# A change to a kernel

A Trainium2 kernel in raw Bass. Each change is traced through the code before it is run; then its result is given, and at the end why.

## The inputs

The reference program's inputs, by name, type and shape:

~~~text
x: float32 [4, 256, 128]
ctx_1024: float32 [4, 1601, 128]
fside_BxSxS2_0: float32 [4, 256, 1601]
mask_Bx1x1xS2_ff0: float32 [4, 1, 1, 1601]
L0_attn_Wqkv: float32 [384, 128]
L0_attn_Wo: float32 [128, 128]
L0_xattn_Wq: float32 [4, 128, 16, 64]
L0_xattn_Wk: float32 [4, 128, 16, 64]
L0_xattn_Wv: float32 [4, 128, 16, 64]
L0_xattn_Wo: float32 [4, 16, 64, 128]
L0_xattn_Wth: float32 [4, 1, 32]
L0_xattn_bth: float32 [4, 32]
L0_xattn_Wto: float32 [4, 32, 1]
L0_xattn_bto: float32 [4, 1]
L0_xattn_Wf1: float32 [4, 128, 512]
L0_xattn_bf1: float32 [4, 512]
L0_xattn_Wf2: float32 [4, 512, 128]
L0_xattn_bf2: float32 [4, 128]
L0_ffn_Wg: float32 [8, 128]
L0_ffn_W1: float32 [8, 256, 128]
L0_ffn_W2: float32 [8, 128, 256]
L0_ffn_W3: float32 [8, 256, 128]
~~~

## The kernel

This version passes the check below. Parts that the changes do not touch are left out, as marked.

~~~python
from contextlib import ExitStack
import concourse.bass as bass
from concourse import mybir
F32 = mybir.dt.float32
F32R = mybir.dt.float32r
ALU = mybir.AluOpType
ACT = mybir.ActivationFunctionType
P = 128
B, S, D, T = 4, 256, 128, 1601
FT = S // P
L, HEADS, HD, HID = 4, 16, 64, 32
STEPS = L * B
PAIRS = HEADS // 2
UNITS = HEADS * FT
TT = -(-T // P)
LAST = T - (TT - 1) * P
TE = T + T % 2
TG = 4
WIDE = 400
CUT = 3 * WIDE
HALVES = ((0, 800), (800, T))
FILT, FB = 512, 4
SH, SHD, GH = 16, 8, 4
SG = SH // GH
E, EH, CAP = 8, 256, 128
TOK = B * S
TILES = TOK // P
BIG = 3.0e38
FIRST = ("XN1", "XN2", "H0", "H1", "Y")
GROUPS = STEPS * PAIRS
def bank6_slots(G):
    s, p = divmod(G, PAIRS)
    slots = [[], [], [], []]
    if s >= 1 and p in (2, 3):
        slots[0].append(("XN2" if p == 2 else "H1", s - 1))
        slots[2].append(("H0" if p == 2 else "Y", s - 1))
    if p == 6 and s < STEPS - 1:
        slots[2].append(("XN1", s + 1))
    if G >= 1:
        slots[1].append(("PVb", G - 1))
        slots[2].append(("O", G - 1))
    slots[3].append(("PVa", G))
    return slots
def bank7_slots(G):
    if G == GROUPS - 1:
        return [[("V2", G)], [], [], []]
    return [[("V2", G)], [("QK", G + 1)], [("V0", G + 1)], [("V1", G + 1)]]
DRAIN6 = [("PVb", GROUPS - 1), ("O", GROUPS - 1)] + [(name, STEPS - 1) for name in ("XN2", "H0", "H1", "Y")]
ALL6 = [("XN1", 0)] + [t for G in range(GROUPS) for slot in bank6_slots(G) for t in slot] + DRAIN6
ALL7 = [("V0", 0), ("V1", 0), ("QK", 0)] + [t for G in range(GROUPS) for slot in bank7_slots(G) for t in slot]
SIX = {task: i for i, task in enumerate(ALL6)}
SEVEN = {task: i for i, task in enumerate(ALL7)}
assert len(SIX) == len(ALL6) and len(SEVEN) == len(ALL7)
BY_DMA = 1
CHAINED = HID + 1
CHAINED_FIRST = HID
CHUNKS = B * SG
assert 2 * CHUNKS == L * PAIRS
LINE_PAIR = 3
TINY = 1e-20
FIRST_BATCH = 0
HBANKS = (4, 6, 0, 2)
NORMS = 2
def every_pair(emit):
    for G in range(GROUPS):
        emit(G // PAIRS, G % PAIRS, G)
def groups_turned(s, u):
    return (s * UNITS + u) * 4 - 3
def weights_row(G):
    return G // PAIRS // B * PAIRS + G % PAIRS
def build(nc, d):
    with ExitStack() as ctx:
        def sb(name, shape):
            return ctx.enter_context(nc.sbuf_tensor(name, shape, F32))
        def sem(name):
            return ctx.enter_context(nc.semaphore(name))
        psum = ctx.enter_context(nc.psum_tensor("banks", [P, 8, 512], F32))
        ident = sb("ident", [P, P])
        half = sb("half", [P, 8])
        TERMS = STEPS * HID
        knot = sb("knot", [P, TERMS])
        neg_knot = sb("neg_knot", [P, TERMS])
        slope = sb("slope", [P, TERMS])
        line = sb("line", [P, STEPS])
        level = sb("level", [P, STEPS])
        nbto = sb("nbto", [P, STEPS])
        nbto_dma = sb("nbto_dma", [P, 1])
        xs = sb("xs", [P, B, FT, D])
        dist = sb("dist", [P, 2, FT, T])
        maskb = sb("maskb", [P, T])
        relu = sb("relu", [P, 2, FT, T])
        sums = sb("sums", [P, 2, FT, T])
        ctxT = sb("ctxT", [P, 2, 2, TE])
        ctxT_in = sb("ctxT_in", [P, T])
# ... lines 95 to 100 left out
        wf2 = sb("wf2", [P, FB, D])
        bf1 = sb("bf1", [P, FB])
        bf2 = sb("bf2", [P, D])
        xcur = sb("xcur", [P, FT, D])
        xmid = sb("xmid", [P, FT, D])
        xn = sb("xn", [P, FT, D])
        xnT = sb("xnT", [P, 2, S])
        product = sb("product", [P, 4, P])
        qk_sb = sb("qk_sb", [P, 2, 2, 2, S])
        nmA = sb("nmA", [P, 4])
        nm = sb("nm", [P, 4])
        rsum = sb("rsum", [P, 2, 4])
        rinv = sb("rinv", [P, 4])
        outT = sb("outT", [P, FT, P])
        hT = sb("hT", [P, FB, S])
        bn = sb("bn", [P, TILES, 6])
        mv = sb("mv", [P, TILES, 2])
        vv = sb("vv", [P, TILES])
        sd = sb("sd", [P, TILES])
        rs = sb("rs", [P, TILES])
        def sems(*names):
            return [sem(n) for n in names]
        (made, coef_set, begun, x_back, wo_zero) = sems("made", "coef_set", "begun", "x_back", "wo_zero")
        added = sems("added0", "added1")
        (multiplied, product_copied, product_st) = sems("multiplied", "product_copied", "product_st")
        wqk_ld = sems("wqk_ld0", "wqk_ld1")
        (six, six_copied, seven, seven_copied) = sems("six", "six_copied", "seven", "seven_copied")
        (const_ld, coef_ld, x_ld, xT_ld, out_st) = sems("const_ld", "coef_ld", "x_ld", "xT_ld", "out_st")
        (dist_ld, gate_ld, sa_ri, mo_n, carried) = sems("dist_ld", "gate_ld", "sa_ri", "mo_n", "carried")
        w_ld = sems("w_ld0", "w_ld1")
        wo_ld = sems("wo_ld0", "wo_ld1")
        (mask_ld, ctxT_ld, ffn_ld) = sems("mask_ld", "ctxT_ld", "ffn_ld")
        (ctxT_high, ctxT_split, qk_high, x_kept) = sems("ctxT_high", "ctxT_split", "qk_high", "x_kept")
        exp_ld = sems("expert_ld0", "expert_ld1")
        w2_ld = sem("w2_ld")
        (half_set, nmask_done, dve_chain, var_ready, std_ready, x_written,
         xn_done) = sems("half_set", "nmask_done", "dve_chain", "var_ready",
                         "std_ready", "x_written", "xn_done")
        (scores, scored, exped, turned, turn_copied, rinv_done,
         relu_done, term_done) = sems("scores", "scored", "exped", "turned", "turn_copied",
                                      "rinv_done", "relu_done", "term_done")
        (sa_qkv, sa_rope, sa_turned, sa_qm, sa_scores, sa_scored, sa_exp, sa_pT, sa_pTc,
         sa_pv, sa_on, sa_oT, sa_oTc, sa_y) = sems(
            "sa_qkv", "sa_rope", "sa_turned", "sa_qm", "sa_scores", "sa_scored", "sa_exp", "sa_pT",
            "sa_pTc", "sa_pv", "sa_on", "sa_oT", "sa_oTc", "sa_y")
        sa_added = sem("sa_added")
        (mo_x, mo_xT, mo_xTc, mo_sc, mo_scc, mo_max, mo_e, mo_w, mo_wT, mo_h, mo_sil, mo_g, mo_y,
         mo_acc, out_ready) = sems(
            "mo_x", "mo_xT", "mo_xTc", "mo_sc", "mo_scc", "mo_max", "mo_e", "mo_w", "mo_wT", "mo_h",
            "mo_sil", "mo_g", "mo_y", "mo_acc", "out_ready")
        kept = nc.dram_tensor("kept", (P, TOK), F32).ap()
        products = nc.dram_tensor("products", (L * PAIRS, P, 2, P), F32).ap()
        cos = wf1[:, :].rearrange("p (a b) -> p a b", a=FT)
        sin = wf2[:, :, :].rearrange("p f d -> p (f d)").rearrange("p (a b) -> p a b", a=FT)
        flatH = hT[:, :, :].rearrange("p a b -> p (a b)")
        wqkvT, cmask, sa_xT = flatH[:, 0:3 * D], flatH[:, 3 * D:6 * D], flatH[:, 6 * D:8 * D]
        woT = outT[:, 0, :]
        hmask = sb("hmask", [P, SH])
        flatT = probT[:, :, :, :].rearrange("p a b c -> p (a b c)")
        flatV = value[:, :, :, :].rearrange("p i a b -> p (i a b)")
        qkr = flatT[:, 0:512].rearrange("p (a b) -> p a b", a=2)
        rot1 = flatT[:, 512:1024].rearrange("p (a b) -> p a b", a=2)
        rot2 = flatT[:, 1024:1536].rearrange("p (a b) -> p a b", a=2)
        qkT = flatT[:, 1536:2048].rearrange("p (a b) -> p a b", a=2)
        o_sa = flatT[:, 2048:2304].rearrange("p (a b) -> p a b", a=2)
        oT_sa = flatT[:, 2304:2560]
        v_sa = flatT[:, 2560:3072].rearrange("p (i a b) -> p i a b", i=2, a=FT)
        wqk = flatV[:, 2304:3328].rearrange("p (i r a c) -> p i r a c", i=2, r=2, a=2)
        qm = flatV[:, 0:2048].rearrange("p (i a b) -> p i a b", i=2, a=GH)
        s_sa = prob[:, :, 0:1536].rearrange("p i (a b) -> p i a b", a=GH)
        pT_sa = sums[:, 1, 0, 0:1536].rearrange("p (a b) -> p a b", a=GH)
        nm_sa = sb("nm_sa", [P, 2, 2, GH])
        rs_sa = sb("rs_sa", [P, 2, 2, GH])
        ri_sa = sb("ri_sa", [P, 2, GH])
        x_sa = hT[:, :, :].rearrange("p a b -> p (a b)")
        flatD1 = dist[:, 1].rearrange("p a b -> p (a b)")
        w_in, b_in, c_in, w_neg, w_abs, w_tmp = (flatD1[:, i * TERMS:(i + 1) * TERMS] for i in range(6))
        by_step = lambda x: x.rearrange("p (s j) -> p s j", j=HID)
        flatR = relu[:, :, :, :].rearrange("p a b c -> p (a b c)")
        flatD = dist[:, :, :, :].rearrange("p a b c -> p (a b c)")
        x2T = flatR[:, 0:TOK]
        sil = flatR[:, TOK:2 * TOK].rearrange("p (a b) -> p a b", a=2)
        x2 = flatD[:, 0:TOK].rearrange("p (a b) -> p a b", a=TILES)
        yout = x2
        acc = flatD[:, TOK:2 * TOK].rearrange("p (a b) -> p a b", a=TILES)
        w13 = flatD[:, 2 * TOK:2 * TOK + 4 * EH].rearrange("p (a b) -> p a b", a=2)
        wgT = flatD[:, 3 * TOK:3 * TOK + E]
        w2 = flatD[:, 4 * TOK:4 * TOK + E * EH].rearrange("p (a b) -> p a b", a=E)
        flatN = sums[:, 0].rearrange("p a b -> p (a b)")
        flatC = sums[:, 1].rearrange("p a b -> p (a b)")
        flatP = prob[:, :, :].rearrange("p a b -> p (a b)")
        rooms = ((flatR, 2, 6), (flatP, 0, 3), (flatT, 0, 3), (flatV, 0, 3), (flatC, 0, 3))
        gat = [room[:, i * TOK:(i + 1) * TOK] for room, lo, hi in rooms for i in range(lo, hi)]
        sc8 = flatN[0:E, 0:TOK]
        work = flatN[0:E, TOK:2 * TOK]
        ex8 = flatN[0:E, 2 * TOK:3 * TOK]
# ... lines 197 to 204 left out
        def tiles_of(g):
            return range(4 * g, min(4 * g + 4, TT))
        def rows_of(t):
            return P if t < TT - 1 else LAST
        block = ctx.enter_context(nc.Block())
        def apart(eng):
            eng.sem_inc(carried, 1)
        @block.sync
        def _(sp):
            sp.sem_inc(scored, 2)
            sp.sem_inc(turn_copied, 2)
            sp.sem_inc(term_done, 2)
            sp.sem_inc(sa_added, 1)
            for dst, name in ((wqkvT, "wqkvT"), (ident[:], "ident"), (cos, "cos"), (sin, "sin"), (hmask[:], "hmask"),
                              (cmask, "cmask"), (woT, "woT")):
# ... lines 220 to 222 left out
            for dst, name in ((w_in, "wth"), (b_in, "bth"), (c_in, "wto"), (nbto[:], "bto")):
                sp.dma_start(dst, d[name].to_broadcast(dst.shape)).then_inc(coef_ld, 16)
            sp.dma_start(dist[:, 0], f_tiles[0]).then_inc(dist_ld, 16)
            sp.dma_start(maskb[:], d["mask"][0].to_broadcast([P, T])).then_inc(mask_ld, 16)
            sp.dma_start(xs[:], x_tiles).then_inc(x_ld, 16)
            def load_wo(half, row):
                for h in range(2):
                    k = slice(h * HD, (h + 1) * HD)
                    sp.dma_start(wo[k, half, h, :], d["wo"][row, k]).then_inc(wo_ld[half], 16)
            sp.wait_ge(wo_zero, 1)
            for p in range(2):
                sp.dma_start(wpair[:, p, 2], d["wv"][p]).then_inc(w_ld[p], 16)
                load_wo(p, p)
            def load_ctxT(s):
                sp.dma_start(ctxT_in[:], d["ctxT"][s % B]).then_inc(ctxT_ld, 16)
            def load_ffn(s):
                layer = s // B % L
                for dst, name in ((wf1, "wf1"), (wf2, "wf2"), (bf1, "bf1")):
                    sp.dma_start(dst[:], d[name][layer]).then_inc(ffn_ld, 16)
                sp.dma_start(bf2[:], d["bf2"][layer].to_broadcast([P, D])).then_inc(ffn_ld, 16)
            def pair(s, p, G):
                if G + 2 < GROUPS:
                    sp.wait_ge(turned, 1 if G == 0 else groups_turned(s, 4 * p) + 4)
                    sp.wait_ge(seven, SEVEN["V2", G] + 1)
                    sp.dma_start(wpair[:, p % 2, 0:2], products[weights_row(G + 2)]).then_inc(w_ld[p % 2], 16)
                    sp.dma_start(wpair[:, p % 2, 2], d["wv"][weights_row(G + 2)]).then_inc(w_ld[p % 2], 16)
                if p == PAIRS - 1 and s < STEPS - 1:
                    sp.wait_ge(ctxT_split, s + 1)
                    load_ctxT(s + 1)
                elif p == 4 and s < STEPS - 2:
                    sp.wait_ge(made, HID * (s + 1) + 1)
                    sp.wait_ge(relu_done, HID * (s + 1))
                    sp.dma_start(dist[:, s % 2], f_tiles[(s + 2) % B]).then_inc(dist_ld, 16)
                elif p == 1 and s < STEPS - 2:
                    sp.wait_ge(term_done, HID * (s + 1) + 3)
                    for i in range(2):
                        sp.wait_ge(added[i], 16 * (CHAINED_FIRST + s * CHAINED + 1))
                    sp.dma_start(maskb[:], d["mask"][(s + 2) % B].to_broadcast([P, T])).then_inc(mask_ld, 16)
                elif p == 5 and s % B == 0 and s > 0:
                    sp.wait_ge(x_written, B + s)
                    load_ffn(s)
                if G == 1:
                    sp.wait_ge(x_written, B)
                    sp.dma_start(kept, xs[:].rearrange("p b t d -> p (b t d)")).then_inc(x_kept, 16)
                if 1 <= G < GROUPS - 1:
                    sp.wait_ge(six, SIX["O", G - 1] + 1)
                    load_wo((p + 1) % 2, weights_row(G + 1))
            load_ctxT(0)
            sp.wait_ge(nmask_done, 1)
            sp.dma_start(maskb[:], d["mask"][1].to_broadcast([P, T])).then_inc(mask_ld, 16)
            sp.wait_ge(dist_ld, 16)
            sp.dma_start(dist[:, 1], f_tiles[1]).then_inc(dist_ld, 16)
            def store_products(i):
                sp.wait_ge(product_copied, i + 1)
                sp.dma_start(products[2 * i:2 * i + 2].rearrange("r p a c -> p r a c"),
                             product[:].rearrange("p (r a) c -> p r a c", r=2)).then_inc(product_st, 16)
# ... lines 279 to 310 left out
            sp.wait_ge(ctxT_ld, 16 * STEPS)
            sp.wait_ge(ffn_ld, 16 * 4 * L)
            for ld in w_ld:
                sp.wait_ge(ld, 32 * GROUPS // 2)
            for ld in wo_ld:
                sp.wait_ge(ld, 32 * GROUPS // 2)
            sp.wait_ge(mask_ld, 16 * STEPS)
        @block.gpsimd
        def _(pool):
            nc.gpsimd.memset(ctxT[:, :, :, T:TE], 0.0)
            nc.gpsimd.memset(wo[:], 0.0).then_inc(wo_zero, 1)
            nc.gpsimd.memset(half[:], 0.5).then_inc(half_set, 1)
            pool.wait_ge(half_set, 1)
            def root(n, width):
                pool.wait_ge(var_ready, n + 1)
                nc.gpsimd.tensor_tensor(sd[:, 0:width], vv[:, 0:width], half[:, 0:width], ALU.pow
                                        ).then_inc(std_ready, 1)
            def add(n, parity, buf):
                for i, (lo, hi) in enumerate(HALVES):
                    if n > 0:
                        pool.wait_ge(added[i], 16 * n)
                    nc.gpsimd.dma_start(sums[:, parity, BY_DMA, lo:hi], buf[:, lo:hi], accum_op=ALU.add
                                        ).then_inc(added[i], 16)
            def sa_terms():
                for n in range(HID):
                    b, i = divmod(n, 2 * SG)
                    if b == B - 1 and i == 2:
                        root(B - 1, FT)
                    pool.wait_ge(made, n + 1)
                    add(n, 0, relu[:, n % 2, BY_DMA])
                    if b < B - 1 and i == 2 * SG - 1:
                        root(b, FT)
            def pair(s, p, G):
                if p == 1:
                    root(B + NORMS * s, FT)
                if s == STEPS - 1:
                    return
                if p == 6:
                    root(B + NORMS * s + 1, FT)
                for k in range(4):
                    u = 4 * p + k
                    if u == 0:
                        pool.wait_ge(begun, s + 1)
                        pool.wait_ge(nmask_done, s + 2)
                        add(CHAINED_FIRST + s * CHAINED, (s + 1) % 2, maskb)
                    pool.wait_ge(made, (s + 1) * HID + u + 1)
                    add(CHAINED_FIRST + s * CHAINED + u + 1, (s + 1) % 2, relu[:, u % 2, BY_DMA])
            sa_terms()
            every_pair(pair)
            root(B + NORMS * STEPS - 1, FT)
            for n in range(3):
                root(B + NORMS * STEPS + n, TILES)
        @block.tensor
        def _(pe):
            mat = nc.tensor.matmul
            def turn(out, in_, k=P):
                return nc.tensor.transpose(out, in_, ident[0:k, 0:k])
            pe.wait_ge(const_ld, 16 * 7)
            def sa_project(b):
                pe.wait_ge(xT_ld, 16 * (b + 1))
                if b is not FIRST_BATCH:
                    pe.wait_ge(sa_scored, 2 * GH * SG * b)
                for ft in range(FT):
                    mat(psum[:, ft, 0:3 * D], sa_xT[:, ft * P:(ft + 1) * P], wqkvT, start=True, stop=True
                        ).then_inc(sa_qkv, 1)
            def sa_turn(b):
                pe.wait_ge(sa_rope, b + 1)
                for a in range(2):
                    for ft in range(FT):
                        last = turn(psum[:, 2, (2 * a + ft) * P:(2 * a + ft + 1) * P], qkr[:, ft, a * D:(a + 1) * D])
                last.then_inc(sa_turned, 1)
            def sa_head_scores(b, g):
                for h in range(GH):
                    pe.wait_ge(sa_qm, GH * (b * SG + g) + h + 1)
                    mat(psum[:, h, 0:P], qm[:, g % 2, h, 0:P], qkT[:, 1, 0:P], start=True, stop=True)
                    mat(psum[:, h, P:3 * P], qm[:, g % 2, h, P:2 * P], qkT[:, 1, :], start=True, stop=True
                        ).then_inc(sa_scores, 1)
            def sa_turn_group(b, g):
                group = b * SG + g
                for h in range(GH):
                    pe.wait_ge(sa_exp, GH * group + h + 1)
                    for c in range(3):
                        i = 3 * h + c
                        last = turn(psum[:, 4 + i // 4, i % 4 * P:(i % 4 + 1) * P], s_sa[:, g % 2, h, c * P:(c + 1) * P])
                        if i % 4 == 3:
                            last.then_inc(sa_pT, 1)
            def sa_outputs(b, g):
# ... lines 398 to 400 left out
                if g == 0:
                    pe.wait_ge(sa_added, b + 1)
                else:
                    pe.wait_ge(sa_on, group)
                for h in range(GH):
# ... lines 406 to 411 left out
            def multiply_weights(i):
                pe.wait_ge(wqk_ld[i % 2], 16 * (i // 2 + 1))
                for r in range(2):
                    for h in range(2):
                        k = slice(h * HD, (h + 1) * HD)
                        last = mat(psum[:, 4 + h, r * P:(r + 1) * P], wqk[k, i % 2, r, 0, :], wqk[k, i % 2, r, 1, :],
                                   start=True, stop=True)
                last.then_inc(multiplied, 1)
            def sa_batch(b, more):
                for g in range(SG):
                    if b + g > 0:
                        pe.wait_ge(product_copied, b * SG + g)
                    sa_turn_group(b, g)
                    if g < SG - 1:
                        sa_head_scores(b, g + 1)
                    elif more:
                        sa_project(b + 1)
                    else:
                        pe.wait_ge(sa_scored, 2 * GH * SG * B)
                        bank6(("XN1", 0), 0)
                        bank7(("V0", 0), 1)
                        bank7(("V1", 0), 2)
                    sa_outputs(b, g)
                if more:
                    sa_turn(b + 1)
                    sa_head_scores(b + 1, 0)
                pe.wait_ge(sa_on, (b + 1) * SG)
                for ft in range(FT):
                    last = turn(psum[:, 6, ft * P:(ft + 1) * P], o_sa[:, ft, :])
                last.then_inc(sa_oT, 1)
                if not more:
                    bank7(("QK", 0), 0)
                pe.wait_ge(sa_oTc, b + 1)
                for ft in range(FT):
                    last = mat(psum[:, 7, ft * P:(ft + 1) * P], oT_sa[:, ft * P:(ft + 1) * P], woT,
                               start=True, stop=True)
                last.then_inc(sa_y, 1)
            def weights_there(G):
                pe.wait_ge(w_ld[G % 2], 32 * (G // 2 + 1))
            def bank6(task, bank=6):
# ... lines 452 to 455 left out
                if name in ("XN1", "XN2"):
                    pe.wait_ge(xn_done, max(NORMS * at, 1) if name == "XN1" else min(NORMS * at + 3, NORMS * STEPS))
                    for ft in range(FT):
                        last = turn(ps[:, ft * P:(ft + 1) * P], xn[:, ft, :])
# ... lines 460 to 464 left out
                elif name == "Y":
                    for ft in range(FT):
                        for f in range(FB):
                            last = mat(ps[:, ft * P:(ft + 1) * P], hT[:, f, ft * P:(ft + 1) * P], wf2[:, f, :],
                                       start=(f == 0), stop=(f == FB - 1))
                else:
                    if name == "H0":
                        pe.wait_ge(ffn_ld, 16 * 4 * (at // B + 1))
# ... lines 473 to 477 left out
            def bank7(task, bank=7):
# ... lines 479 to 482 left out
                if name == "QK":
                    weights_there(at)
                    pe.wait_ge(six_copied, SIX["XN1", at // PAIRS] + 1)
                    for h in range(2):
                        last = mat(ps[:, h * S:(h + 1) * S], wpair[:, at % 2, h, :], xnT[:, 0], start=True, stop=True)
                else:
                    if name == "V0":
                        weights_there(at)
# ... lines 491 to 506 left out
            def last_value(p):
                return mat(psum[0:LAST, 5, P:2 * P], ctxT_in[:, T - LAST:T], wpair[:, p % 2, 2, :], start=True, stop=True)
# ... lines 509 to 532 left out
            def pair(s, p, G):
                for k in range(4):
                    u = 4 * p + k
                    tasks6, tasks7 = bank6_slots(G)[k], bank7_slots(G)[k]
                    mains = [task for task in tasks6 if task[0] not in FIRST]
                    for task in tasks6:
                        if task[0] in FIRST:
                            bank6(task)
                    if p == 0 and k == 0:
                        pe.wait_ge(ctxT_split, s + 1)
                    if k == 0:
                        pe.wait_ge(seven_copied, SEVEN["QK", G] + 1)
                    unit_scores(s, u, k, p % 2)
                    turns = G > 0 or k > 0
                    by_halves = mains and mains[0][0][0:2] == "PV"
                    if by_halves:
                        both_pv(mains[0], groups_turned(s, u - 1))
                    if turns:
                        unit_turn(s, u, (0, 1), p, k)
                    else:
                        pe.wait_ge(turn_copied, 1)
                        pe.wait_ge(product_copied, CHUNKS)
                        last_value(p).then_inc(turned, 1)
                    if not by_halves:
                        for task in mains:
                            bank6(task)
                    if G == 0 and k == 0:
                        pe.wait_ge(sa_added, B + 1)
                    for task in tasks7:
                        bank7(task)
                    if turns:
                        unit_turn(s, u, (2, 3), p, k)
# ... lines 565 to 618 left out
        def _(act):
            fun = nc.scalar.activation
            def at(n):
                return slice(n, n + 1) if isinstance(n, int) else bass.ds(n, 1)
            def bias_relu(n, buf, slot, tiles=slice(0, FT)):
                act.wait_ge(term_done, n + 1)
                fun(relu[:, buf, tiles], slot[:, tiles], ACT.Relu, bias=neg_knot[:, at(n)]
                    ).then_inc(relu_done, 1)
            def sa_exps(b, g):
                for h in range(GH):
                    for a in range(2):
                        act.wait_ge(sa_scored, 2 * GH * (b * SG + g) + 2 * h + a + 1)
                        part = s_sa[:, g % 2, h, 0:P] if a == 0 else s_sa[:, g % 2, h, P:3 * P]
                        last = fun(part, part, ACT.Exp, scale=-1.0, bias=nm_sa[:, g % 2, a, h:h + 1],
                                   accum_out=rs_sa[:, g % 2, a, h:h + 1])
                    last.then_inc(sa_exp, 1)
            def sa_batch(b, more):
                for g in range(SG):
                    group = b * SG + g
                    flat_pT = pT_sa.rearrange("p a b -> p (a b)")
                    for j in range(3):
                        act.wait_ge(sa_pT, 3 * group + j + 1)
                        fun(flat_pT[:, j * 4 * P:(j + 1) * 4 * P], psum[:, 4 + j, :], ACT.Copy).then_inc(sa_pTc, 1)
                    if g < SG - 1:
                        sa_exps(b, g + 1)
                    elif not more:
                        value_copy("V0", 0, 1)
                        value_copy("V1", 0, 2)
                    act.wait_ge(multiplied, group + 1)
                    if group > 0:
                        act.wait_ge(product_st, 16 * group)
                    fun(product[:].rearrange("p (r h) c -> p h r c", h=2),
                        psum[:, 4:6, 0:2 * P].rearrange("p h (r c) -> p h r c", r=2), ACT.Copy, scale=-float(HD) ** -0.5
                        ).then_inc(product_copied, 1)
                    last = g == SG - 1 and not more
                    if not last:
                        bias_relu(2 * (group + 1), 0, dist[:, 0], slice(0, 1))
                    if g == SG - 1 and more:
                        sa_exps(b + 1, 0)
                    if not last:
                        bias_relu(2 * (group + 1) + 1, 1, dist[:, 0], slice(0, 1))
            def unit_exp(s, u, k, parity):
                n = s * UNITS + u
                act.wait_ge(scored, 2 * n + 4)
                fun(prob[:, k % 2, :], prob[:, k % 2, :], ACT.Exp, scale=-1.0, bias=nm[:, k:k + 1],
                    accum_out=rsum[:, parity, k:k + 1]).then_inc(exped, 1)
            def last_value_copy(p):
                return fun(value[0:LAST, p % 2, TT - 1, :], psum[0:LAST, 5, P:2 * P], ACT.Copy)
# ... lines 667 to 676 left out
            def value_copy(name, G, bank=7):
                act.wait_ge(seven, SEVEN[name, G] + 1)
                ts = tiles_of(int(name[1]))
                fun(value[:, G % 2, ts[0]:ts[-1] + 1, :], psum[:, bank, :].rearrange("p (t q) -> p t q", q=P), ACT.Copy
                    ).then_inc(seven_copied, 1)
            def split_high(s, parity):
                act.wait_ge(ctxT_ld, 16 * (s + 1))
                fun(ctxT[:, parity, 0, 0:T].bitcast(F32R), ctxT_in[:], ACT.Copy).then_inc(ctxT_high, 1)
            def pair(s, p, G):
                if p == 0 and s < STEPS - 1:
                    act.wait_ge(dist_ld, 16 * (s + 2))
                for k in range(4):
                    u = 4 * p + k
                    if k == 0 and G > 0:
                        value_copy("V1", G)
                    elif k == 1:
                        value_copy("V2", G)
                    elif k == 3 and G < GROUPS - 1:
                        value_copy("V0", G + 1)
                    turns = G > 0 or k > 0
                    if s < STEPS - 1:
                        bias_relu((s + 1) * HID + u, k % 2, dist[:, (s + 1) % 2], slice(0, 1))
                    if turns:
                        unit_copy(s, u, (0, 1), p, k)
                    else:
                        act.wait_ge(turned, 1)
                        last_value_copy(p).then_inc(turn_copied, 1)
                    if p == PAIRS - 1 and k == 2 and s < STEPS - 1:
                        split_high(s + 1, (s + 1) % 2)
                    unit_exp(s, u, k, p % 2)
                    if turns:
                        unit_copy(s, u, (2, 3), p, k)
            sa_exps(FIRST_BATCH, 0)
            act.wait_ge(coef_set, 1)
            act.wait_ge(dist_ld, 16)
            for i in range(2):
                bias_relu(i, i, dist[:, 0], slice(0, 1))
            act.wait_ge(half_set, 1)
            split_high(0, 0)
# ... lines 716 to 727 left out
        def _(dve):
            v = nc.vector
            chain = {"base": 0, "n": 0}
            def link(ins):
                chain["n"] += 1
                ins.then_inc(dve_chain, 1)
                dve.wait_ge(dve_chain, chain["base"] + chain["n"])
            def norm_stats(src, width, before):
                for t in range(width):
                    last = v.bn_stats(bn[:, t, :], src(t))
                link(last)
                apart(dve)
                for t in range(width):
                    last = v.bn_aggr(mv[:, t, :], bn[:, t, :])
                link(last)
                v.tensor_scalar(vv[:, 0:width], mv[:, 0:width, 1], before, None, ALU.add).then_inc(var_ready, 1)
            def norm_rest(n, src, width, after, out, done):
                dve.wait_ge(std_ready, n + 1)
                link(v.tensor_scalar(rs[:, 0:width], sd[:, 0:width], after, None, ALU.add))
                link(v.reciprocal(rs[:, 0:width], rs[:, 0:width]))
                for t in range(width):
                    last = v.tensor_scalar(out(t), src(t), mv[:, t, 0:1], rs[:, t:t + 1], ALU.subtract, ALU.mult)
                last.then_inc(done, 1)
            def norm(n, src, width, before, after, out, done):
                norm_stats(src, width, before)
                norm_rest(n, src, width, after, out, done)
            def at(n):
                return slice(n, n + 1) if isinstance(n, int) else bass.ds(n, 1)
            def bias_term(n, buf, first, tiles=range(FT), half=0):
                dve.wait_ge(relu_done, n + 1)
                dve.wait_ge(term_done, n + 2)
                for ft in tiles:
                    start = maskb[:, :] if first else sums[:, half, ft, :]
                    last = v.scalar_tensor_tensor(out=sums[:, half, ft, :], in0=relu[:, buf, ft, :],
                                                  scalar=slope[:, at(n)], in1=start, op0=ALU.mult, op1=ALU.add)
                last.then_inc(term_done, 1)
            def make_term(n, buf, slot):
                v.tensor_scalar(relu[:, buf, BY_DMA, :], slot[:, BY_DMA], knot[:, at(n)], slope[:, at(n)],
                                ALU.max, ALU.mult).then_inc(made, 1)
            def begin_sum(n, slot):
                v.tensor_scalar(sums[:, n % 2, BY_DMA, :], slot[:, BY_DMA], line[:, at(n)], level[:, at(n)],
                                ALU.mult, ALU.add).then_inc(begun, 1)
            def add_line(n, ft, slot):
                return v.scalar_tensor_tensor(out=sums[:, n % 2, ft, :], in0=slot[:, ft], scalar=line[:, at(n)],
                                              in1=sums[:, n % 2, ft, :], op0=ALU.mult, op1=ALU.add)
            def split_low(s, parity):
                high, low = ctxT[:, parity, 0, 0:T], ctxT[:, parity, 1, 0:T]
                dve.wait_ge(ctxT_high, s + 1)
                v.tensor_tensor(low.bitcast(F32R), ctxT_in[:], high, ALU.subtract).then_inc(ctxT_split, 1)
            def coefficients():
                dve.wait_ge(coef_ld, 16 * 4)
                v.tensor_scalar(w_neg, w_in, 0.0, None, ALU.is_lt)
                link(v.scalar_tensor_tensor(out=w_abs, in0=w_in, scalar=-1.0, in1=w_in, op0=ALU.mult, op1=ALU.max))
                link(v.tensor_scalar(w_abs, w_abs, TINY, None, ALU.max))
                v.tensor_scalar(w_tmp, w_neg, 2.0, -1.0, ALU.mult, ALU.add)
                v.scalar_tensor_tensor(out=slope[:], in0=c_in, scalar=-1.0, in1=w_abs, op0=ALU.mult, op1=ALU.mult)
                link(v.reciprocal(knot[:], w_abs))
                link(v.tensor_tensor(knot[:], knot[:], b_in, ALU.mult))
                v.scalar_tensor_tensor(out=w_neg, in0=c_in, scalar=-1.0, in1=w_neg, op0=ALU.mult, op1=ALU.mult)
                link(v.tensor_tensor(knot[:], knot[:], w_tmp, ALU.mult))
                v.tensor_tensor(w_in, w_in, w_neg, ALU.mult)
                v.tensor_tensor(b_in, b_in, w_neg, ALU.mult)
                link(v.tensor_tensor(w_tmp, knot[:], slope[:], ALU.mult))
                v.tensor_scalar(neg_knot[:], knot[:], -1.0, None, ALU.mult).then_inc(coef_set, 1)
                v.tensor_reduce(line[:], by_step(w_in), mybir.AxisListType.X, ALU.add)
                v.tensor_reduce(level[:], by_step(w_tmp), mybir.AxisListType.X, ALU.add)
                link(v.tensor_reduce(w_abs[:, 0:STEPS], by_step(b_in), mybir.AxisListType.X, ALU.add))
                v.tensor_scalar(level[:], level[:], -1.0, None, ALU.mult)
                link(v.scalar_tensor_tensor(out=nbto[:], in0=nbto[:], scalar=-1.0, in1=w_abs[:, 0:STEPS],
                                            op0=ALU.mult, op1=ALU.add))
                dve.wait_ge(mask_ld, 16)
                link(v.tensor_tensor(nbto_dma[:], nbto[:, 0:1], level[:, 0:1], ALU.add))
                for ft in range(FT):
                    last = v.tensor_scalar(sums[:, 0, ft, :], maskb[:], -1.0, nbto_dma[:] if ft == BY_DMA else nbto[:, 0:1],
                                           ALU.mult, ALU.add)
                last.then_inc(nmask_done, 1)
                dve.wait_ge(nmask_done, 1)
            def sa_rotate(b):
                dve.wait_ge(sa_qkv, FT * (b + 1))
                for ft in range(FT):
                    ps = psum[:, ft, 0:2 * D]
                    v.tensor_tensor(rot1[:, ft, :], ps, cos[:, ft, :], ALU.mult)
                    two = [x.rearrange("p (i two) -> p i two", two=2) for x in (rot2[:, ft, :], ps, sin[:, ft, :])]
                    for a in range(2):
                        last = v.tensor_tensor(two[0][:, :, a], two[1][:, :, 1 - a], two[2][:, :, a], ALU.mult)
                    v.tensor_copy(v_sa[:, b % 2, ft, :], psum[:, ft, 2 * D:3 * D])
                link(last)
                v.tensor_tensor(qkr, rot1, rot2, ALU.add).then_inc(sa_rope, 1)
            def sa_mask_queries(g):
                for h in range(GH):
                    v.tensor_scalar(qm[:, g % 2, h, :], qkT[:, 0, :], hmask[:, g * GH + h:g * GH + h + 1], None,
                                    ALU.mult).then_inc(sa_qm, 1)
            def sa_mask_scores(b, g):
                for h in range(GH):
                    dve.wait_ge(sa_scores, GH * (b * SG + g) + h + 1)
                    for a, (lo, hi) in enumerate(((0, P), (P, 3 * P))):
                        apart(dve)
                        v.tensor_tensor_reduce(out=s_sa[:, g % 2, h, lo:hi], in0=psum[:, h, lo:hi],
                                               in1=cmask[:, lo:hi], scale=1.0, scalar=BIG, op0=ALU.add,
                                               op1=ALU.min, accum_out=nm_sa[:, g % 2, a, h:h + 1]
                                               ).then_inc(sa_scored, 1)
            def sa_first_group(b):
                dve.wait_ge(sa_turned, b + 1)
                link(v.tensor_copy(qkT, psum[:, 2, :].rearrange("p (a c) -> p a c", a=2)))
                sa_mask_queries(0)
                sa_mask_scores(b, 0)
                sa_mask_queries(1)
            def sa_term(n):
                if n >= 2:
                    for i in range(2):
                        dve.wait_ge(added[i], 16 * (n - 1))
                make_term(n, n % 2, dist[:, 0])
            def sa_batch(b, more):
                for g in range(SG):
                    group = b * SG + g
                    if g < SG - 1:
                        sa_mask_scores(b, g + 1)
                        if g < SG - 2:
                            sa_mask_queries(g + 2)
                    elif more:
                        sa_rotate(b + 1)
                    else:
                        copy6(("XN1", 0), 0)
                    if g == 1 and not more:
                        norm_stats(lambda t: xs[:, 0, t, :], FT, 0.0)
                    bias_term(2 * group, 0, False, [0])
                    sa_term(2 * group)
                    if g == 1 and not more:
                        norm_rest(B - 1, lambda t: xs[:, 0, t, :], FT, 1e-6, lambda t: xn[:, t, :], xn_done)
                    if g < SG - 1:
                        bias_term(2 * group + 1, 1, False, [0])
                        sa_term(2 * group + 1)
                    elif not more:
                        split_low(0, 0)
                        negate_mask(1)
                    dve.wait_ge(sa_pv, group + 1)
                    v.reciprocal(ri_sa[:], rs_sa[:, g % 2]).then_inc(sa_ri, 1)
                    dve.wait_ge(sa_ri, group + 1)
                    lo, hi = g * GH * SHD, (g + 1) * GH * SHD
                    v.tensor_tensor(o_sa[:, :, lo:hi].rearrange("p a (h c) -> p a h c", c=SHD),
                                    psum[:, 7, 0:2 * GH * SHD].rearrange("p (a h c) -> p a h c", a=2, c=SHD),
                                    ri_sa[:].rearrange("p a (h o) -> p a h o", o=1).to_broadcast([P, 2, GH, SHD]),
                                    ALU.mult).then_inc(sa_on, 1)
                if more:
                    sa_first_group(b + 1)
                dve.wait_ge(sa_oT, b + 1)
                v.tensor_copy(oT_sa, psum[:, 6, 0:S]).then_inc(sa_oTc, 1)
                if not more:
                    copy_qk(0, 0)
                bias_term(2 * (b + 1) * SG - 1, 1, False, [0])
                sa_term(2 * (b + 1) * SG - 1)
                dve.wait_ge(sa_y, b + 1)
                dve.wait_ge(x_ld, 16)
                link(v.tensor_tensor(xcur[:], xs[:, b], psum[:, 7, 0:S].rearrange("p (a c) -> p a c", a=2), ALU.add))
                v.memset(tick[:], 0.0).then_inc(sa_added, 1)
                if more:
                    norm(b, middle, FT, 1e-5, 0.0, lambda t: xs[:, b, t, :], x_written)
            def copy6(task, bank=6):
# ... lines 886 to 892 left out
                elif name == "O":
                    dve.wait_ge(rinv_done, of + 1)
                    for h in range(2):
                        for ft in range(FT):
                            before = xs[:, of // PAIRS % B, ft] if of % PAIRS == 0 and h == 0 else xcur[:, ft]
                            last = v.scalar_tensor_tensor(out=xcur[:, ft], in0=ps[:, (2 * ft + h) * P:(2 * ft + h + 1) * P],
                                                          scalar=rinv[:, 2 * ft + h:2 * ft + h + 1], in1=before,
                                                          op0=ALU.mult, op1=ALU.add)
                        if h == 0:
                            link(last)
                elif name == "Y":
                    if of == 0:
                        dve.wait_ge(x_kept, 16)
                    v.tensor_tensor(xs[:, of % B], xmid[:], ps[:, 0:S].rearrange("p (a c) -> p a c", a=FT), ALU.add
                                    ).then_inc(six_copied, 1)
                    last = None
                    v.memset(tick[:], 0.0).then_inc(x_written, 1)
                else:
                    for i in range(2):
                        f = 2 * int(name[1]) + i
                        last = v.tensor_scalar(hT[:, f, :], ps[:, i * S:(i + 1) * S], bf1[:, f:f + 1], 0.0,
                                               ALU.add, ALU.max)
                if last is not None:
                    last.then_inc(six_copied, 1)
            def copy_qk(G, bank=7):
                ps = psum[:, bank, :]
                dve.wait_ge(seven, SEVEN["QK", G] + 1)
                high, low = (qk_sb[:, G % 2, i].rearrange("p h c -> p (h c)") for i in range(2))
                v.tensor_copy(high.bitcast(F32R), ps).then_inc(qk_high, 1)
                dve.wait_ge(qk_high, G + 1)
                v.tensor_tensor(low.bitcast(F32R), ps, high, ALU.subtract).then_inc(seven_copied, 1)
            def chunked(x, c):
                return x.rearrange("p (a b) -> p a b", a=3) if c == 0 else x
            def unit_add(s, u, k):
                n = s * UNITS + u
                if n >= 2:
                    dve.wait_ge(turned, groups_turned(s, u - 1) + 4)
                for c, (lo, hi) in enumerate(((0, CUT), (CUT, T))):
# ... lines 931 to 934 left out
                    v.tensor_tensor_reduce(
                        out=chunked(prob[:, k % 2, lo:hi], c),
                        in0=psum[:, 0:3, 0:WIDE] if c == 0 else psum[:, 3, 0:hi - lo],
                        in1=chunked(sums[:, s % 2, k // 2, lo:hi], c), scale=1.0, scalar=BIG if c == 0 else nmA[:, k:k + 1],
                        op0=ALU.add, op1=ALU.min, accum_out=(nmA if c == 0 else nm)[:, k:k + 1]).then_inc(scored, 1)
            def invert_sums(G):
                dve.wait_ge(exped, 4 * (G + 1))
                v.reciprocal(rinv[:], rsum[:, G % 2, :]).then_inc(rinv_done, 1)
            def negate_mask(n):
                dve.wait_ge(mask_ld, 16 * (n + 1))
                v.tensor_scalar(maskb[:], maskb[:], -1.0, nbto[:, at(n)], ALU.mult, ALU.add
                                ).then_inc(nmask_done, 1)
            def middle(t):
                return xcur[:, t, :]
            def end_attention(s):
                norm_rest(min(B + NORMS * s + 2, B + NORMS * STEPS - 1), middle, FT, 1e-6, lambda t: xn[:, t, :], xn_done)
                dve.wait_ge(ffn_ld, 16 * 4 * (s // B + 1))
                link(v.tensor_tensor(xmid[:], xcur[:], bf2[:].rearrange("p (o c) -> p o c", o=1).to_broadcast([P, FT, D]),
                                     ALU.add))
            def pair(s, p, G):
                more = s < STEPS - 1
                slot = dist[:, (s + 1) % 2]
                for k in range(4):
                    u = 4 * p + k
                    n = (s + 1) * HID + u
                    tasks6 = bank6_slots(G)[k]
                    for task in tasks6:
                        if task[0] in FIRST:
                            copy6(task)
                    if p == 0:
                        if k == 0:
                            dve.wait_ge(term_done, HID * (s + 1) + 2)
                        elif k == 2:
                            for i in range(2):
                                dve.wait_ge(added[i], 16 * (CHAINED_FIRST + s * CHAINED))
                    unit_add(s, u, k)
                    if k == 1 and G >= 1:
                        invert_sums(G - 1)
                    if p == 0 and k == 0 and more:
                        dve.wait_ge(dist_ld, 16 * (s + 2))
                        begin_sum(s + 1, slot)
                        dve.wait_ge(nmask_done, s + 2)
                    if p == 0 and k == 3:
                        if s >= 1:
                            dve.wait_ge(six_copied, SIX["O", G - 1] + 1)
                        norm_stats(middle, FT, 1e-5 if s == 0 else 0.0)
                    elif p == 5 and k == 3 and more:
                        dve.wait_ge(x_written, s + 2)
                        norm_stats(lambda t: xs[:, (s + 1) % B, t, :], FT, 0.0)
                    if more:
                        bias_term(n, k % 2, u == 0, [0], (s + 1) % 2)
                    if p == 1 and k == 1:
                        if s >= 1:
                            end_attention(s - 1)
                        else:
                            norm_rest(B, middle, FT, 0.0, lambda t: xs[:, B - 1, t, :], x_written)
                    elif p == 6 and k == 1 and more:
                        norm_rest(B + NORMS * s + 1, lambda t: xs[:, (s + 1) % B, t, :], FT, 1e-6,
                                  lambda t: xn[:, t, :], xn_done)
                    for task in tasks6:
                        if task[0] not in FIRST:
                            copy6(task)
                    if more:
                        for i in range(2):
                            dve.wait_ge(added[i], 16 * (CHAINED_FIRST + s * CHAINED + (u if u >= 2 else 0)))
                        make_term(n, k % 2, slot)
                    if k == 1 and G < GROUPS - 1:
                        copy_qk(G + 1)
                    if p == LINE_PAIR and k == 3 and more:
                        dve.wait_ge(term_done, n + 3)
                        link(add_line(s + 1, 0, slot))
                    elif p == LINE_PAIR + 1 and k == 3 and s < STEPS - 2:
                        negate_mask(s + 2)
                    if p == PAIRS - 1 and k == 2 and more:
                        split_low(s + 1, (s + 1) % 2)
# ... lines 1010 to 1012 left out
            coefficients()
            dve.wait_ge(dist_ld, 16)
            for ft in range(FT):
                last = add_line(0, ft, dist[:, 0])
            link(last)
            for b in range(B):
# ... lines 1019 to 1032 left out
            dve.wait_ge(x_back, 16)
            link(v.tensor_tensor(acc.rearrange("p t d -> p (t d)"), x2.rearrange("p t d -> p (t d)"), x_sa, ALU.add))
            norm(first + 1, lambda t: acc[:, t, :], TILES, 1e-5, 0.0, lambda t: x2[:, t, :], mo_x)
            dve.wait_ge(mo_x, 1)
# ... lines 1037 to 1042 left out
            def gate(i):
                dve.wait_ge(mo_sil, i + 1)
                v.tensor_tensor(gat[i // 2][:, i % 2 * 512:(i % 2 + 1) * 512], sil[:, i % 2, :],
                                psum[:, HBANKS[i % 4] + 1, :], ALU.mult).then_inc(mo_g, 1)
            assert 2 * (CAP // 8) == 4 * E
            for r in range(CAP // 8):
                link(v.max(top8[:], work))
                if r == 0:
                    v.tensor_scalar(sm8[:, 0:1], top8[:, 0:1], -1.0, None, ALU.mult).then_inc(mo_max, 1)
                    v.memset(tick[:], 0.0).then_inc(mo_scc, 1)
                gate(2 * r)
# ... lines 1054 to 1057 left out
            dve.wait_ge(ctxT_ld, 16 * STEPS)
            link(v.tensor_tensor_reduce(out=w8, in0=ex8, in1=keep, scale=1.0, scalar=0.0, op0=ALU.mult,
                                        op1=ALU.add, accum_out=sm8[:, 1:2]))
            link(v.reciprocal(sm8[:, 2:3], sm8[:, 1:2]))
            v.tensor_scalar(w8, w8, sm8[:, 2:3], None, ALU.mult).then_inc(mo_w, 1)
            dve.wait_ge(mo_wT, 1)
            link(v.tensor_copy(wT[:], psum[:, 6, 0:TILES * E].rearrange("p (t e) -> p t e", e=E)))
            for e in range(E):
                if e >= 1:
                    dve.wait_ge(mo_acc, 2 * e)
                for c in range(2):
                    dve.wait_ge(mo_y, 2 * e + c + 1)
                    for i in range(4):
                        t = 4 * c + i
                        last = v.scalar_tensor_tensor(out=acc[:, t, :], in0=psum[:, 2 * (e % 2) + c, i * P:(i + 1) * P],
                                                      scalar=wT[:, t, e:e + 1], in1=acc[:, t, :],
                                                      op0=ALU.mult, op1=ALU.add)
                    last.then_inc(mo_acc, 1)
            dve.wait_ge(mo_acc, 2 * E)
            norm(first + 2, lambda t: acc[:, t, :], TILES, 1e-5, 0.0, lambda t: yout[:, t, :], out_ready)
def kernel(**inputs):
# ... lines 1079 to 1081 left out
    def f(name):
        return np.ascontiguousarray(inputs[name])
# ... lines 1084 to 1094 left out
    sign = np.tile(np.array([-1.0, 1.0], np.float32), SHD // 2)
    wide = lambda a: np.tile(a.astype(np.float32), (1, 2 * SH)).reshape(FT, P, 2 * D).transpose(1, 0, 2)
# ... lines 1097 to 1099 left out
    arrays = {
# ... lines 1101 to 1103 left out
        "wqk": wqk.reshape(L * PAIRS, P, 2, P), "wv": by_pair(Wv).reshape(L * PAIRS, P, P), "wo": Wo.reshape(L * PAIRS, P, D),
        "wth": f("L0_xattn_Wth").reshape(L, HID)[steps].reshape(1, -1),
        "bth": f("L0_xattn_bth")[steps].reshape(1, -1),
        "wto": f("L0_xattn_Wto").reshape(L, HID)[steps].reshape(1, -1),
# ... lines 1108 to 1117 left out
    d = {n: nc.dram_tensor("in_" + n, a.shape, F32, kind="ExternalInput").ap() for n, a in arrays.items()}
    d["out"] = nc.dram_tensor("out", (B, S, D), F32, kind="ExternalOutput").ap()
# ... lines 1120 to 1122 left out
~~~

## The check

Each version is built for the chip and then run in the instruction-level simulator with its race detector on. The run must end, and the outputs must be finite and agree with the reference within bounds. A version can fail by a data race, a semaphore race, a deadlock, NaN or inf, wrong values, a read of memory that it has not written, or a refusal by the build. The simulator fills memory that was never written with NaN and refuses most reads of bytes that still belong to an earlier tile.

## Change 1, to the kernel above

~~~diff
--- before.py
+++ after.py
@@ -53,7 +53,8 @@
 assert len(SIX) == len(ALL6) and len(SEVEN) == len(ALL7)
 BY_DMA = 1
 CHAINED = HID + 1
-CHAINED_FIRST = HID
+CHAINED_FIRST = HID // 2 + 1
+MADE_FIRST = HID // 2
 CHUNKS = B * SG
 assert 2 * CHUNKS == L * PAIRS
 LINE_PAIR = 3
@@ -122,6 +123,7 @@
             return [sem(n) for n in names]
         (made, coef_set, begun, x_back, wo_zero) = sems("made", "coef_set", "begun", "x_back", "wo_zero")
         added = sems("added0", "added1")
+        (odd_made, odd_added) = sems("odd_made", "odd_added")
         (multiplied, product_copied, product_st) = sems("multiplied", "product_copied", "product_st")
         wqk_ld = sems("wqk_ld0", "wqk_ld1")
         (six, six_copied, seven, seven_copied) = sems("six", "six_copied", "seven", "seven_copied")
@@ -169,6 +171,7 @@
         qm = flatV[:, 0:2048].rearrange("p (i a b) -> p i a b", i=2, a=GH)
         s_sa = prob[:, :, 0:1536].rearrange("p i (a b) -> p i a b", a=GH)
         pT_sa = sums[:, 1, 0, 0:1536].rearrange("p (a b) -> p a b", a=GH)
+        odd_sum = sums[:, 1, BY_DMA]
         nm_sa = sb("nm_sa", [P, 2, 2, GH])
         rs_sa = sb("rs_sa", [P, 2, 2, GH])
         ri_sa = sb("ri_sa", [P, 2, GH])
@@ -250,7 +253,7 @@
                     sp.wait_ge(ctxT_split, s + 1)
                     load_ctxT(s + 1)
                 elif p == 4 and s < STEPS - 2:
-                    sp.wait_ge(made, HID * (s + 1) + 1)
+                    sp.wait_ge(made, MADE_FIRST + s * HID + 1)
                     sp.wait_ge(relu_done, HID * (s + 1))
                     sp.dma_start(dist[:, s % 2], f_tiles[(s + 2) % B]).then_inc(dist_ld, 16)
                 elif p == 1 and s < STEPS - 2:
@@ -332,14 +335,28 @@
                     nc.gpsimd.dma_start(sums[:, parity, BY_DMA, lo:hi], buf[:, lo:hi], accum_op=ALU.add
                                         ).then_inc(added[i], 16)
             def sa_terms():
+                pool.wait_ge(coef_set, 1)
+                pool.wait_ge(dist_ld, 16)
                 for n in range(HID):
                     b, i = divmod(n, 2 * SG)
                     if b == B - 1 and i == 2:
                         root(B - 1, FT)
-                    pool.wait_ge(made, n + 1)
-                    add(n, 0, relu[:, n % 2, BY_DMA])
+                    if n % 2 == 0:
+                        pool.wait_ge(made, n // 2 + 1)
+                        add(n // 2, 0, relu[:, 0, BY_DMA])
+                    else:
+                        to = odd_sum if n == 1 else relu[:, 1, BY_DMA]
+                        if n > 3:
+                            pool.wait_ge(odd_added, n // 2 - 1)
+                        nc.gpsimd.tensor_scalar(to, dist[:, 0, BY_DMA], knot[:, n:n + 1], slope[:, n:n + 1],
+                                                ALU.max, ALU.mult).then_inc(odd_made, 1)
+                        pool.wait_ge(odd_made, n // 2 + 1)
+                        if n > 1:
+                            nc.gpsimd.tensor_tensor(odd_sum, odd_sum, to, ALU.add).then_inc(odd_added, 1)
                     if b < B - 1 and i == 2 * SG - 1:
                         root(b, FT)
+                pool.wait_ge(odd_added, HID // 2 - 1)
+                add(HID // 2, 0, odd_sum)
             def pair(s, p, G):
                 if p == 1:
                     root(B + NORMS * s, FT)
@@ -353,7 +370,7 @@
                         pool.wait_ge(begun, s + 1)
                         pool.wait_ge(nmask_done, s + 2)
                         add(CHAINED_FIRST + s * CHAINED, (s + 1) % 2, maskb)
-                    pool.wait_ge(made, (s + 1) * HID + u + 1)
+                    pool.wait_ge(made, MADE_FIRST + s * HID + u + 1)
                     add(CHAINED_FIRST + s * CHAINED + u + 1, (s + 1) % 2, relu[:, u % 2, BY_DMA])
             sa_terms()
             every_pair(pair)
@@ -833,10 +850,10 @@
                 sa_mask_scores(b, 0)
                 sa_mask_queries(1)
             def sa_term(n):
-                if n >= 2:
+                if n % 2 == 0:
                     for i in range(2):
-                        dve.wait_ge(added[i], 16 * (n - 1))
-                make_term(n, n % 2, dist[:, 0])
+                        dve.wait_ge(added[i], 16 * (n // 2))
+                    make_term(n, 0, dist[:, 0])
             def sa_batch(b, more):
                 for g in range(SG):
                     group = b * SG + g
@@ -972,6 +989,9 @@
                         invert_sums(G - 1)
                     if p == 0 and k == 0 and more:
                         dve.wait_ge(dist_ld, 16 * (s + 2))
+                        if s == 0:
+                            for i in range(2):
+                                dve.wait_ge(added[i], 16 * CHAINED_FIRST)
                         begin_sum(s + 1, slot)
                         dve.wait_ge(nmask_done, s + 2)
                     if p == 0 and k == 3:
~~~

### Trace

1. Hunks in order.
- Constants: `CHAINED_FIRST` goes from 32 to 17, and `MADE_FIRST = 16` is new.
- Semaphores `odd_made` and `odd_added` are new.
- `odd_sum = sums[:, 1, BY_DMA]` is a new view.
- Sync: the `made` threshold before the `dist[:, s % 2]` reload changes.
- Pool `sa_terms`: waits on `coef_set` and `dist_ld`. Even n adds by DMA from `relu[:, 0, 1]`. Odd n is computed on Pool into `odd_sum` or `relu[:, 1, 1]`. A final DMA add of `odd_sum` follows.
- Pool `pair`: the `made` threshold changes.
- Vector `sa_term`: even n only, new `added` wait, buffer 0 always.
- Vector `pair`: at s=0, p=0, k=0 there is a wait on `added` before `begin_sum`.

2. Count of `made`. The printed calls are `sa_term(2 * group)`, `sa_term(2 * group + 1)` and `sa_term(2 * (b + 1) * SG - 1)`, covering n=0..31 over 16 groups. Only even n calls `make_term`, so `made` ends this phase at 16 = `MADE_FIRST`. Pool waits `n // 2 + 1`: n=0 gives 1, n=16 gives 9, n=30 gives 16. In `pair`, s=0 u=0 waits 17, s=0 u=31 waits 48, and s=1 u=0 waits 16+32+1 = 49. These equal the increments of the matching `make_term` calls.

3. Count of `added`. Even adds use indices 0..15, the final one is `add(HID // 2, ...)` = 16, and the mask add is `CHAINED_FIRST` = 17. Each waits 16 times its index, so DMAs on one semaphore never overlap. Step 0 uses indices 17..49 (mask plus 32 terms), and step 1 starts at 17+33 = 50. The waits at k=2 (272 for s=0, 800 for s=1) therefore mean that every add into the sum has landed. The Trainium skill says that only the full 16 of a DMA means its data has landed, and these thresholds are full multiples with at most one DMA per semaphore in flight.

4. Does `make_term` overwrite `relu[:, 0, 1]` while a DMA reads it? For n=2 Vector waits 16, after index 0. For n=16 it waits 128, after indices 0..7. For n=30 it waits 240, after 0..14. Each threshold covers the preceding reader. For n=0 the wait is for 0, which holds at once; nothing has read the buffer before.

5. Pool odd chain, first trips.
- n=1 writes `odd_sum`, `odd_made`=1, waits 1, no add.
- n=3 writes `relu[:, 1, 1]`, waits `odd_made` 2, so both the n=1 output and this term are complete. It then adds, `odd_added`=1.
- n=5 first waits `odd_added` >= 1, which closes both the overwrite of `relu[:, 1, 1]` and the later read of `odd_sum`. It then waits `odd_made` 3.
- n=17 waits `odd_added` 7: n=3,5,...,15 gives seven.
- n=31 waits 14, adds, and the count is 15.

The final wait is `HID // 2 - 1` = 15, exact. The Trainium skill warns that consecutive Pool instructions are no barrier among its cores; every dependence here carries a completion wait anyway.

6. Who writes the inputs of the Pool `tensor_scalar`? `dist[:, 0]` comes from the first load, and `dist_ld` 16 can only be that load, because Sync waits 16 before issuing the next. `knot` is finished by its last linked multiply and `coef_set` is incremented by the later `neg_knot` instruction. `slope` is written without its own link, several Vector instructions and several waited links earlier. Is it covered? The Vector queue is strict FIFO by the Trainium skill, and the `knot`, `w_tmp` links after it were waited for before `neg_knot` issued. `coef_set` follows all of them, so `slope` is settled.

7. Operand legality. All operands are SBUF fp32 and no PSUM is touched. The two pointer scalars are `[P, 1]` of one dtype. Inputs and outputs are `[P, T]`. The max-then-mult pair matches `make_term`, so values match apart from summation order.

8. Does `odd_sum` collide with another user of `sums[:, 1]`? `pT_sa` is `sums[:, 1, 0, 0:1536]`, which is ft 0, while `odd_sum` is ft 1. `flatC` views belong to the closing phase. Vector writes the same bytes in `begin_sum(1, slot)`; the added wait at s=0 is 16*17 = 272, which includes the final DMA that reads `odd_sum`, and that DMA waited on `odd_added` 15. Both the reads and the writes are ordered before it.

9. `relu[:, 1, 1]` in the main loop: Vector writes it at s=0 u=1 after waiting `added` 272, so Pool's last read at n=31 is behind it. Scalar's `bias_relu` in this phase uses `slice(0, 1)`, tile 0 only, hence different bytes.

10. Sync reload of `dist[:, 0]` at s=0, p=4: it waits `made` >= 17. The seventeenth increment comes from `make_term` at u=0, issued after Vector waited 272, which is after all Pool reads of `dist[:, 0, 1]`. At s=1 it waits 49, the first term of the next step, with the readers of `dist[:, 1]` earlier on the Vector queue. The other reader, Scalar, stays covered by `relu_done`.

11. Can the waits cycle? Pool's `coef_set` needs Vector's `coefficients`, which needs loads. `root(0)` follows n=7 on Pool; Vector emits `var_ready` in `norm` after `sa_term(7)`, now empty, and Pool's n=7 needs only its own chain. In the last batch `root(3)` precedes n=26. Vector issues `norm_stats` at g=1 before `sa_term(26)`, which waits 208, thirteen adds, the last at n=24 and issued before that root. `norm_rest` follows and gets `std_ready`. For the new 272 wait, Pool must reach `add(16)`, which needs `made` 16 from `sa_term(30)`, already issued in the last group. Only after it does Pool wait for `begun`. No cycle is seen.

12. Value of the base sum: `sums[:, 0, 1]` gets its mask and `add_line(0, ...)` before the SA loop, linked, and the first add waits `made` 1, later still. Fifteen accumulations plus the n=1 term give sixteen odd terms; sixteen even adds complete 32. The first reader, `unit_add` at k=2, waits 272.

13. Unseen lines 279 to 310 and 1019 to 1032 could hold a count on `made` or `added`; nothing printed points to one. Two semaphores are the only extra resource.

14. Forecast: no fault follows from the printed lines. The riskiest new access is `odd_sum` sharing bytes with `begin_sum(1)`, closed by `dve.wait_ge(added[i], 16 * CHAINED_FIRST)`. A pass is expected.

Verdict before the run: it passes the check (chance of passing: 86 in 100).

### Result

The version passed the check. It also gave the right result on a Trainium2 chip.

## Why change 1 passed

A near version failed with a semaphore race:

~~~text
SemaphoreRace: DVE (I-40566) increments semaphore 100:made from 2 to 3 and is not ordered after Pool (I-1230)'s wait for it >= 2, which can be met by Pool (I-1228) (incremented it to 2) and also by this update: on hardware the wait may pass after either.
~~~

From that version to this one (the hunks that bear on the fault; 3 others are left out):

~~~diff
--- before.py
+++ after.py
@@ -123,5 +124,5 @@
         (made, coef_set, begun, x_back, wo_zero) = sems("made", "coef_set", "begun", "x_back", "wo_zero")
         added = sems("added0", "added1")
-        odd_added = sem("odd_added")
+        (odd_made, odd_added) = sems("odd_made", "odd_added")
         (multiplied, product_copied, product_st) = sems("multiplied", "product_copied", "product_st")
         wqk_ld = sems("wqk_ld0", "wqk_ld1")
@@ -342,20 +343,18 @@
                         root(B - 1, FT)
                     if n % 2 == 0:
-                        pool.wait_ge(made, n + 1)
+                        pool.wait_ge(made, n // 2 + 1)
                         add(n // 2, 0, relu[:, 0, BY_DMA])
                     else:
                         to = odd_sum if n == 1 else relu[:, 1, BY_DMA]
+                        if n > 3:
+                            pool.wait_ge(odd_added, n // 2 - 1)
+                        nc.gpsimd.tensor_scalar(to, dist[:, 0, BY_DMA], knot[:, n:n + 1], slope[:, n:n + 1],
+                                                ALU.max, ALU.mult).then_inc(odd_made, 1)
+                        pool.wait_ge(odd_made, n // 2 + 1)
                         if n > 1:
-                            pool.wait_ge(odd_added, n // 2)
-                        nc.gpsimd.tensor_scalar(to, dist[:, 0, BY_DMA], knot[:, n:n + 1], slope[:, n:n + 1],
-                                                ALU.max, ALU.mult).then_inc(made, 1)
-                        pool.wait_ge(made, n + 1)
-                        if n == 1:
-                            pool.sem_inc(odd_added, 1)
-                        else:
                             nc.gpsimd.tensor_tensor(odd_sum, odd_sum, to, ALU.add).then_inc(odd_added, 1)
                     if b < B - 1 and i == 2 * SG - 1:
                         root(b, FT)
-                pool.wait_ge(odd_added, HID // 2)
+                pool.wait_ge(odd_added, HID // 2 - 1)
                 add(HID // 2, 0, odd_sum)
             def pair(s, p, G):
~~~

The easiest place to break was the count by which Pool learns that its own odd term is finished. In the near version `made` had two incrementers: Vector's `make_term` for even n and Pool's `tensor_scalar` for odd n. Pool then waited `pool.wait_ge(made, n + 1)`.

At n=1 that is `made` >= 2. Vector's n=2 term waits only for `added` at 16, that is, for the first DMA add. Nothing orders it after Pool's wait, or after Pool's own increment that the wait counts. The message says exactly this: the wait `can be met by Pool (I-1228)` and also by DVE (I-40566). If Vector's increment arrived first, the wait could pass before the odd term was complete.

Here the odd `tensor_scalar` ends in `.then_inc(odd_made, 1)` and Pool waits `pool.wait_ge(odd_made, n // 2 + 1)`. Only Pool increments `odd_made`, so 1 at n=1 and 16 at n=31 each need every odd term so far. `made` is now Vector's alone, 16 after this phase, and `pool.wait_ge(made, n // 2 + 1)` counts the same even terms.

The deciding rule, that no increment ordered neither after a wait nor after the increments it counts may also meet that wait, rests on the message. The simulator run passed, and the chip gave the right result.

The trace in hindsight. The forecast was right. Steps 2 and 5 decide it: they show `made` reaching 16 from even n only, and the `odd_made` and `odd_added` counts being exact.

A gap remains. No step asks which engines increment each counting semaphore, or whether another increment could meet a wait on `made` or `odd_made`; that is the near version's failure. Step 2 records that only even n calls `make_term`, but not that `make_term` alone increments `made`. Step 13's doubt about left-out lines is settled as far as this run goes: no unseen count on `made` or `added` broke the check. Step 11's order of `root` and the adds is likewise borne out by a run that ended.

To carry over. When work counted by one semaphore is split between two engines, list every increment of it and check that none ordered neither after a wait nor after the increments it counts can meet that wait in place of the intended one; then recount the thresholds for each engine's share.
